# Layer-1 result write-back to the second gather table: two node tiles per DMA, with the completion counts adjusted

A Trainium2 kernel in raw Bass, reviewed for correctness before it was run.

## The reference

~~~python
import numpy as np
import jax
import jax.numpy as jnp
def _softmax(x, axis=-1):
    return jax.nn.softmax(x, axis=axis)
def _gelu(x):
    return jax.nn.gelu(x, approximate=True)
def _silu(x):
    return jax.nn.silu(x)
def _sigmoid(x):
    return jax.nn.sigmoid(x)
def _layernorm(x, axis=-1, eps=1e-05):
    m = jnp.mean(x, axis=axis, keepdims=True)
    v = jnp.var(x, axis=axis, keepdims=True)
    return (x - m) / jnp.sqrt(v + eps)
def _scatter_add(tgt, idx, src, axis=0):
    return tgt.at[idx].add(src)
def _segment_sum(src, seg, n):
    return jax.ops.segment_sum(src, seg, n)
kernel_name = 'mk_gps_d1_gnn_r8_0906a6'
def setup_inputs(seed: int=0):
    np.random.seed(seed)
    _w = jnp.asarray
    def _rec_inputs():
        import jax
        import jax.numpy as jnp
        _gk = jax.random.key(seed)
        x = -5.39e-05 + 0.9998 * jax.random.normal(jax.random.fold_in(_gk, 1), (12500, 256), jnp.float32)
        _s = jax.random.randint(jax.random.fold_in(_gk, 2), (100000,), 0, 12500, jnp.int32)
        _d = jax.random.randint(jax.random.fold_in(_gk, 3), (100000,), 0, 12500, jnp.int32)
        _loop = jnp.arange(12500, dtype=jnp.int32)
        src = jnp.concatenate([_s, _d, _loop])
        dst = jnp.concatenate([_d, _s, _loop])
        _o = jnp.argsort(dst, stable=True)
        src = src[_o]
        dst = dst[_o]
        return (x, src, dst)
    x, src, dst = _rec_inputs()
    def _L0_gnn_setup():
        import jax, jax.numpy as jnp
        import numpy as np
        NUM_NODES = 12500
        IN_CH = 256
        HIDDEN = 128
        OUT_CH = 256
        NUM_EDGES = 400000
        def gcn_conv(x, W, b, src, dst, num_nodes):
            h = x @ W
            loop = jnp.arange(num_nodes, dtype=src.dtype)
            s = jnp.concatenate([src, loop])
            d = jnp.concatenate([dst, loop])
            deg = jax.ops.segment_sum(jnp.ones_like(d, dtype=h.dtype), d, num_segments=num_nodes)
            dinv = jnp.where(deg > 0, jax.lax.rsqrt(deg), 0.0)
            norm = dinv[s] * dinv[d]
            msg = h[s] * norm[:, None]
            out = jax.ops.segment_sum(msg, d, num_segments=num_nodes)
            return out + b
        key = jax.random.key(seed)
        k1, k2, k3, k4 = jax.random.split(key, 4)
        edge_index = jax.random.randint(k1, (2, NUM_EDGES), 0, NUM_NODES, dtype=jnp.int64)
        node_features = jax.random.normal(k2, (NUM_NODES, IN_CH), dtype=jnp.float32)
        W1 = jax.random.normal(k3, (IN_CH, HIDDEN), dtype=jnp.float32) * (1.0 / np.sqrt(IN_CH))
        b1 = jnp.zeros((HIDDEN,), dtype=jnp.float32)
        W2 = jax.random.normal(k4, (HIDDEN, OUT_CH), dtype=jnp.float32) * (1.0 / np.sqrt(HIDDEN))
        b2 = jnp.zeros((OUT_CH,), dtype=jnp.float32)
        return {'node_features': node_features, 'W1': W1, 'b1': b1, 'W2': W2, 'b2': b2, 'edge_index': edge_index}
    _L0_gnn_all = _L0_gnn_setup()
    _L0_gnn_in = {k: v for k, v in _L0_gnn_all.items() if k in ('W1', 'b1', 'W2', 'b2')}
    del _L0_gnn_all
    def _L0_mix_setup():
        import jax, jax.numpy as jnp
        import numpy as np
        BN_EPS = 1e-05
        key = jax.random.key(seed)
        ks = jax.random.split(key, 4)
        B, N, D = (8, 1024, 256)
        outD = 256
        s = 1.0 / np.sqrt(D)
        return {'feature': jax.random.normal(ks[0], (B, N, D), dtype=jnp.float32), 'W_qk': jax.random.normal(ks[1], (2, D, D), dtype=jnp.float32) * s, 'b_qk': jnp.zeros((2, D), dtype=jnp.float32), 'W_v': jax.random.normal(ks[2], (D, outD), dtype=jnp.float32) * s, 'b_v': jnp.zeros((outD,), dtype=jnp.float32), 'gamma': jnp.ones((D,), dtype=jnp.float32), 'beta': jnp.zeros((D,), dtype=jnp.float32)}
    _L0_mix_all = _L0_mix_setup()
    _L0_mix_in = {k: v for k, v in _L0_mix_all.items() if k in ('W_qk', 'b_qk', 'W_v', 'b_v', 'gamma', 'beta')}
    del _L0_mix_all
    def _L0_ffn_setup():
        import jax, jax.numpy as jnp
        import numpy as np
        B, S, D = (8, 512, 256)
        H = 4 * D
        CAPACITY = 0.5
        key = jax.random.key(seed)
        ks = jax.random.split(key, 6)
        x = jax.random.normal(ks[0], (B, S, D), dtype=jnp.float32)
        attention_mask = jnp.zeros((B, 1, 1, S), dtype=jnp.float32)
        wr = jax.random.normal(ks[1], (D, 1), dtype=jnp.float32) * 0.02
        br = jnp.zeros((1,), dtype=jnp.float32)
        w1 = jax.random.normal(ks[2], (D, H), dtype=jnp.float32) * 0.02
        b1 = jnp.zeros((H,), dtype=jnp.float32)
        w2 = jax.random.normal(ks[3], (H, D), dtype=jnp.float32) * 0.02
        b2 = jnp.zeros((D,), dtype=jnp.float32)
        return {'x': x, 'attention_mask': attention_mask, 'wr': wr, 'br': br, 'w1': w1, 'b1': b1, 'w2': w2, 'b2': b2}
    _L0_ffn_all = _L0_ffn_setup()
    _L0_ffn_in = {k: v for k, v in _L0_ffn_all.items() if k in ('attention_mask', 'wr', 'br', 'w1', 'b1', 'w2', 'b2')}
    del _L0_ffn_all
    return {'x': x, 'src': src, 'dst': dst, 'L0_gnn_W1': _L0_gnn_in['W1'], 'L0_gnn_b1': _L0_gnn_in['b1'], 'L0_gnn_W2': _L0_gnn_in['W2'], 'L0_gnn_b2': _L0_gnn_in['b2'], 'L0_mix_W_qk': _L0_mix_in['W_qk'], 'L0_mix_b_qk': _L0_mix_in['b_qk'], 'L0_mix_W_v': _L0_mix_in['W_v'], 'L0_mix_b_v': _L0_mix_in['b_v'], 'L0_mix_gamma': _L0_mix_in['gamma'], 'L0_mix_beta': _L0_mix_in['beta'], 'L0_ffn_attention_mask': _L0_ffn_in['attention_mask'], 'L0_ffn_wr': _L0_ffn_in['wr'], 'L0_ffn_br': _L0_ffn_in['br'], 'L0_ffn_w1': _L0_ffn_in['w1'], 'L0_ffn_b1': _L0_ffn_in['b1'], 'L0_ffn_w2': _L0_ffn_in['w2'], 'L0_ffn_b2': _L0_ffn_in['b2']}
def reference(x, src, dst, L0_gnn_W1, L0_gnn_b1, L0_gnn_W2, L0_gnn_b2, L0_mix_W_qk, L0_mix_b_qk, L0_mix_W_v, L0_mix_b_v, L0_mix_gamma, L0_mix_beta, L0_ffn_attention_mask, L0_ffn_wr, L0_ffn_br, L0_ffn_w1, L0_ffn_b1, L0_ffn_w2, L0_ffn_b2):
    import jax
    import jax.numpy as jnp
    def _L0_gnn_ref(node_features, W1, b1, W2, b2, edge_index):
        import jax, jax.numpy as jnp
        import numpy as np
        NUM_NODES = 12500
        IN_CH = 256
        HIDDEN = 128
        OUT_CH = 256
        NUM_EDGES = 400000
        def gcn_conv(x, W, b, src, dst, num_nodes):
            h = x @ W
            loop = jnp.arange(num_nodes, dtype=src.dtype)
            s = jnp.concatenate([src, loop])
            d = jnp.concatenate([dst, loop])
            deg = jax.ops.segment_sum(jnp.ones_like(d, dtype=h.dtype), d, num_segments=num_nodes)
            dinv = jnp.where(deg > 0, jax.lax.rsqrt(deg), 0.0)
            norm = dinv[s] * dinv[d]
            msg = h[s] * norm[:, None]
            out = jax.ops.segment_sum(msg, d, num_segments=num_nodes)
            return out + b
        src, dst = (edge_index[0], edge_index[1])
        x = gcn_conv(node_features, W1, b1, src, dst, NUM_NODES)
        x = jax.nn.relu(x)
        x = gcn_conv(x, W2, b2, src, dst, NUM_NODES)
        return x
    def _L0_mix_ref(feature, W_qk, b_qk, W_v, b_v, gamma, beta):
        import jax, jax.numpy as jnp
        import numpy as np
        BN_EPS = 1e-05
        QK = jnp.einsum('bnd,kde->bkne', feature, W_qk) + b_qk[None, :, None, :]
        value = jnp.einsum('bnd,de->bne', feature, W_v) + b_v
        query = QK[:, 0]
        key = QK[:, 1]
        sm = jax.nn.softmax(key, axis=1)
        lam = jnp.einsum('bnd,bne->bde', sm, value)
        mean = jnp.mean(lam, axis=(0, 2), keepdims=True)
        var = jnp.var(lam, axis=(0, 2), keepdims=True)
        bn = (lam - mean) * jax.lax.rsqrt(var + BN_EPS)
        bn = bn * gamma[None, :, None] + beta[None, :, None]
        return jnp.einsum('bnd,bde->bne', query, bn)
    def _L0_ffn_ref(x, attention_mask, wr, br, w1, b1, w2, b2):
        import jax, jax.numpy as jnp
        import numpy as np
        B, S, D = (8, 512, 256)
        H = 4 * D
        CAPACITY = 0.5
        b, s, d = x.shape
        weights = (jnp.einsum('bsd,do->bso', x, wr) + br)[..., 0]
        k = max(1, int(CAPACITY * s))
        kk = k - 1 if k > 1 else 1
        _, idx = jax.lax.top_k(weights, k)
        sel_idx = idx[:, :kk]
        sel = jnp.take_along_axis(x, sel_idx[:, :, None], axis=1)
        h = jax.nn.gelu(jnp.einsum('bkd,dh->bkh', sel, w1) + b1)
        y = jnp.einsum('bkh,hd->bkd', h, w2) + b2
        w_sel = jnp.take_along_axis(weights, sel_idx, axis=1)
        y = y * w_sel[..., None]
        batch_idx = jnp.arange(b)[:, None]
        processed = jnp.zeros_like(x).at[batch_idx, sel_idx].set(y)
        return processed + x
    edge_index = jnp.stack([src, dst])
    xn = _layernorm(x, axis=-1)
    x = x + _L0_gnn_ref(xn, L0_gnn_W1, L0_gnn_b1, L0_gnn_W2, L0_gnn_b2, edge_index) + _L0_mix_ref(xn[None], L0_mix_W_qk, L0_mix_b_qk, L0_mix_W_v, L0_mix_b_v, L0_mix_gamma, L0_mix_beta)[0]
    x = x + _L0_ffn_ref(_layernorm(x, axis=-1)[None], L0_ffn_attention_mask, L0_ffn_wr, L0_ffn_br, L0_ffn_w1, L0_ffn_b1, L0_ffn_w2, L0_ffn_b2)[0]
    return x
_drawn_inputs = setup_inputs
def setup_inputs(seed=0):
    import zlib
    import numpy as np
    out = dict(_drawn_inputs(seed))
    spreads = {'L0_gnn_b1': (0.0, 0.8),
     'L0_gnn_b2': (0.0, 0.8),
     'L0_mix_b_qk': (0.0, 0.1),
     'L0_mix_b_v': (0.0, 0.1),
     'L0_mix_gamma': (1.0, 0.2),
     'L0_mix_beta': (0.0, 0.1),
     'L0_ffn_b1': (0.0, 0.8),
     'L0_ffn_b2': (0.0, 0.8)}
    factors = {'L0_gnn_W1': 8.0, 'L0_gnn_W2': 7.446, 'L0_ffn_wr': 8.0, 'L0_ffn_w1': 8.0, 'L0_ffn_w2': 8.0}
    for name, (base, spread) in spreads.items():
        noise = np.random.default_rng([zlib.crc32(name.encode()), seed]).standard_normal(out[name].shape)
        drawn = base * np.exp(spread * noise) if base else spread * noise
        out[name] = jnp.asarray(drawn.astype(out[name].dtype))
    for name, factor in factors.items():
        out[name] = (out[name] * factor).astype(out[name].dtype)
    return out
~~~

## The kernel before

This version passed the check below.

Parts that the change does not touch are left out, as marked.

~~~python
import concourse.bass as bass
from concourse import mybir
from contextlib import ExitStack
import math
def gps_layer_kernel(nc, x, src, dst, W1, b1, W2, b2, W_qk, b_qk, W_v, b_v, gamma, beta, attention_mask, wr, br,
                     w1, fb1, w2, fb2, out):
    f32, bf16, i32, i16 = mybir.dt.float32, mybir.dt.bfloat16, mybir.dt.int32, mybir.dt.int16
    ALU, ACT, AX = mybir.AluOpType, mybir.ActivationFunctionType, mybir.AxisListType
    ds = bass.ds
    P = 128
    N, D = x.shape
    F = W1.shape[1]
    HID = w1.shape[1]
    E = src.shape[0]
    TILES = math.ceil(N / P)
    TWOS = TILES // 2
    LAST = N - (TILES - 1) * P
    KD, KH = D // P, HID // P
    HALF = 8
    PAIR = 2 * HALF
    PAIRS = 4 * math.ceil(math.ceil(E / (PAIR * P)) / 4)
    SUB = 32
    SUBS = P // SUB
    WIN = 12
    UNIT = 2
    OH_BUFS = 4
    LANE = 2
    XT_BUFS = 3
    LEAD = 2
    H1_SLOTS = 4
    SETS = 4
    ROW = PAIR * P
    CHUNKS = PAIRS * PAIR
    EDGES_IN_LAST = E - (PAIRS - 1) * ROW
    PAD_NODE = TILES * P - 1
    LAST_CHUNKS = math.ceil(EDGES_IN_LAST / P)
    GROUP = 14
    GROUPS = TILES // GROUP
    DEG_GROUPS = 4
    UNITS = PAIRS // UNIT // DEG_GROUPS
    ALL_UNITS = PAIRS // UNIT
    LANES = UNIT * PAIR // LANE
    TABLE1_PARTS = [(g * GROUP, (g + 1) * GROUP) for g in range(GROUPS - 1)]
    TABLE1_PARTS += [(TILES - GROUP, TILES - GROUP // 2), (TILES - GROUP // 2, TILES)]
    CTL_TILE = 4 * ROW // F
    KSEL = max(1, int(0.5 * N)) - 1
    EPS = 1e-5
    assert D == KD * P and F == P and HID == KH * P and GROUPS * GROUP == TILES and PAIRS <= P
    assert DEG_GROUPS * UNITS * UNIT == PAIRS and 1 < DEG_GROUPS < GROUPS - 2
    assert LEAD < XT_BUFS and 4 * ROW + 26 * PAIRS <= F * TILES and UNITS <= GROUP and ALL_UNITS % 2 == 0 and UNITS + GROUP <= ALL_UNITS and SUB >= WIN
    assert 0 < EDGES_IN_LAST <= ROW and PAD_NODE >= N and 2 * TWOS == TILES and 2 < TWOS
    assert HALF < LAST_CHUNKS and PAIRS % 2 == 0 and TILES // 2 + 1 < PAIRS // 2 - 1
    ctx = ExitStack()
    with ctx:
        def sb(name, shape, dt=f32):
            return ctx.enter_context(nc.sbuf_tensor(name, shape, dt))
        def sem(name):
            return ctx.enter_context(nc.semaphore(name))
        table = [nc.dram_tensor(f"table{i}", [TILES * P, F], f32).ap() for i in range(2)]
        base_rows = nc.dram_tensor("base_rows", [TILES * P, D], f32).ap()
        xs = sb("xs", [P, TILES, D])
        acc = sb("acc", [P, TILES + 1, F])
        indices = sb("indices", [P, CHUNKS + 2 * SETS * PAIR])
        src_idx = indices[:, 0:CHUNKS // 2].bitcast(i16)
# ... lines 65 to 85 left out
        ARENA = 12160
# ... lines 87 to 131 left out
        ET = carve(KD, 2 * P)
        En = carve(2, KD, P)
        behind_En = at[0]
        GT = carve(KD, D, start=of_keys)
# ... lines 136 to 151 left out
        H = carve(KH, P)
# ... lines 153 to 158 left out
        BITS = 3
        CAND = (1 << BITS) - 1
        ROUNDS = [(b, min(BITS, 31 - b)) for b in range(0, 31, BITS)][::-1]
# ... lines 162 to 170 left out
        assert selection_end <= PAIR * F and PAIRS % 2 == 0
        accf = acc[:, 0:TILES, :].rearrange("p t f -> p (t f)")
        src_rows_i = accf[:, 0:ROW].bitcast(i32)
        src_rows = accf[:, ROW:2 * ROW]
        dst_rows_i = accf[:, 2 * ROW:3 * ROW].bitcast(i32)
        dst_rows = accf[:, 3 * ROW:4 * ROW]
        HG = GROUP // 2
        STEPS = TILES // HG
        acc_slots = TILES * F // (HG * D)
        arena_slots = (ARENA - selection_end) // (HG * D)
        SLOTS = acc_slots + 2 + arena_slots
        assert SLOTS == STEPS and indices.shape[1] == HG * D and folded.shape[1] == HG * D
        BY_ACT = 3
        STORED_BY_ACT = range(STEPS // 2 + 1, STEPS - 1, 2)
        ON_DVE = HG - BY_ACT
# ... lines 186 to 198 left out
        bank = [ctx.enter_context(nc.psum_tensor(f"bank{i}", [P, 512], f32)) for i in range(8)]
# ... lines 200 to 255 left out
        s_xfl = [sem(f"extra_visit_added{i}") for i in range(2)]
        s_fin = sem("table2_tile_ready")
        s_fin0 = sem("table2_tile_biased")
        s_tab2 = sem("table2_written")
        s_mxn = sem("mix_xn_ready")
        s_mT = sem("mix_xn_transposed")
# ... lines 262 to 303 left out
        base_t = base_rows.rearrange("(t p) d -> p t d", p=P)
        table_t = [t.rearrange("(t p) f -> p t f", p=P) for t in table]
        out_t = out[0:(TILES - 1) * P, :].rearrange("(t p) d -> p t d", p=P)
        def row(ap, n=P):
# ... lines 308 to 311 left out
        def within(eng, value, least, most):
            return eng.snap(nc.s_assert_within(value, least, most, skip_runtime_bounds_check_because=own_table))
        def control_words(engine_type, g, first, n):
            _, words = nc.values_load_multi_w_load_instructions(
                ctl[0:1, ds(g, 1), first:first + n].rearrange("p a c -> p (a c)"), engines=[engine_type], min_val=0,
                max_val=(1 << 31) - 1, skip_runtime_bounds_check_because=own_table)
            return words
        def places(eng, word):
            return [(within(eng, (word >> (16 * h + 7)) & (P - 1), 0, TILES - 1),
                     within(eng, (word >> (16 * h)) & (P - 1), 0, P - 1)) for h in range(2)]
        def next_turns(eng, word):
            return [within(eng, (word >> (16 + 8 * h)) & (P - 1), 0, P - 1) for h in range(2)]
        def stage(eng, word, k):
            rel = eng.snap(word >> (8 * k))
            return within(eng, rel & 0x7F, 0, TILES - 1), eng.snap((rel >> 7) & 1)
        def extra_steps(eng, engine_type, g, word):
            begin = nc.values_load(ctl[0:1, ds(g, 1), 3:4].rearrange("p a c -> p (a c)"), engines=[engine_type],
                                   min_val=0, max_val=2 * (TILES + 1) * PAIRS)
            begin = eng.snap(begin)
            windows = [within(eng, (word >> (8 * h)) & 0xFF, 1, TILES) for h in range(2)]
            return [(begin, windows[0]), (eng.snap(begin + windows[0] + 1), windows[1])]
        @block.sync
        def _(sp):
            sp.wait_ge(s_pad, 2)
            whole = (PAIRS - 1) // 16 * 16
            full = (PAIRS - 1) * ROW
            def load_edges(rows_i, e, landed):
                sp.dma_start(rows_i[0:whole, :], e[0:whole * ROW].rearrange("(p e) -> p e", e=ROW)).then_inc(landed, 16)
                sp.dma_start(rows_i[whole:PAIRS - 1, :],
                             e[whole * ROW:full].rearrange("(p e) -> p e", e=ROW)).then_inc(landed, 16)
                sp.dma_start(rows_i[PAIRS - 1:PAIRS, 0:EDGES_IN_LAST],
                             e[full:E].rearrange("(a e) -> a e", a=1)).then_inc(landed, 16)
            def load_x(g):
                tiles = slice(g * GROUP, min((g + 1) * GROUP, TILES - 1))
                sp.dma_start(xs[:, tiles, :], x_tiles[:, tiles, :]).then_inc(s_x[g], 16)
            load_edges(dst_rows_i, dst, s_dst)
            load_x(0)
            load_edges(src_rows_i, src, s_src)
            for g in range(1, GROUPS):
                load_x(g)
            sp.wait_ge(s_tail_zero, 1)
            sp.dma_start(xs[0:LAST, TILES - 1, :], x[(TILES - 1) * P:N, :]).then_inc(s_xtail, 16)
            sp.dma_start(gW2[:, :], W2).then_inc(s_small, 16)
            sp.dma_start(b1row[:, :], row(b1)).then_inc(s_small, 16)
            sp.dma_start(crow[:, :], row(b2)).then_inc(s_small, 16)
            sp.dma_start(wrrow[:, :], row(wr.rearrange("d o -> (d o)"))).then_inc(s_small, 16)
            sp.dma_start(fb2row[:, :], row(fb2)).then_inc(s_small, 16)
            sp.dma_start(brcol[:, :], row(br)).then_inc(s_small, 16)
            with nc.allow_non_contiguous_dma("per-partition biases"):
                sp.dma_start(fb1col[:, :], fb1.rearrange("(k p) -> p k", p=P)).then_inc(s_small, 16)
                sp.dma_start(sm[:, 8:10], gamma.rearrange("(k p) -> p k", p=P)).then_inc(s_small, 16)
                sp.dma_start(sm[:, 10:12], beta.rearrange("(k p) -> p k", p=P)).then_inc(s_small, 16)
                sp.dma_start(sm[:, 12:14], b_qk[0, :].rearrange("(k p) -> p k", p=P)).then_inc(s_small, 16)
                sp.dma_start(sm[:, 14:16], b_qk[1, :].rearrange("(k p) -> p k", p=P)).then_inc(s_small, 16)
            for first, past in TABLE1_PARTS:
                sp.wait_ge(s_hAe, past)
                sp.dma_start(table_t[0][:, first:past, :], acc[:, first:past, :]).then_inc(s_tab1, 16)
            with sp.Fori(0, TILES) as t:
                sp.wait_ge(s_fin, t + 1)
                sp.dma_start(table_t[1][:, ds(t, 1), :], acc[:, ds(t, 1), :]).then_inc(s_tab2, 16)
            sp.wait_ge(s_mixed, 1)
            sp.dma_start(fw1, w1.rearrange("(k p) h -> p k h", p=P)).then_inc(s_fw, 16)
            sp.dma_start(fw2, w2.rearrange("(k p) d -> p k d", p=P)).then_inc(s_fw, 16)
            sp.sem_inc(s_basew, 16)
            with sp.Fori(0, TILES) as t:
                sp.wait_ge(s_base, t + 1)
                sp.dma_start(base_t[:, ds(t, 1), :], base.rearrange("p (a d) -> p a d", a=1)).then_inc(s_basew, 16)
            sp.wait_ge(s_basew, 16 * (TILES + 1))
            def load_base(i):
                sp.dma_start(slots[i], base_t[:, i * HG:(i + 1) * HG, :]).then_inc(s_tl[i], 16)
            for i in range(acc_slots + 1):
                load_base(i)
            sp.wait_ge(s_part, 1)
            load_base(acc_slots + 1)
            sp.wait_ge(s_wd, TILES)
            for i in range(acc_slots + 2, SLOTS):
                load_base(i)
            for j in range(STEPS):
                if j in STORED_BY_ACT:
                    continue
                sp.wait_ge(s_tf, j + 1)
                if j < STEPS - 1:
                    sp.dma_start(out_t[:, j * HG:(j + 1) * HG, :], slots[j])\
                      .then_inc(s_to[j], 16)
                else:
                    sp.dma_start(out_t[:, j * HG:j * HG + ON_DVE, :], slots[j][:, 0:ON_DVE, :])\
                      .then_inc(s_to[j], 16)
                    sp.wait_ge(s_tf, j + 2)
                    sp.dma_start(out_t[:, j * HG + ON_DVE:TILES - 1, :], slots[j][:, ON_DVE:HG - 1, :])\
                      .then_inc(s_to[j], 16)
                    sp.dma_start(out[(TILES - 1) * P:N, :], slots[j][0:LAST, HG - 1, :])\
                      .then_inc(s_to[j], 16)
            for i in range(STEPS):
                sp.wait_ge(s_to[i], 16 if i < STEPS - 1 else 16 * 3)
        @block.gpsimd
        def _(pool):
            pool.memset(dst_rows_i[0:PAIRS, EDGES_IN_LAST:ROW], PAD_NODE).then_inc(s_pad, 1)
            pool.memset(src_rows_i[0:PAIRS, EDGES_IN_LAST:ROW], 0).then_inc(s_pad, 1)
            pool.memset(xs[:, TILES - 1, :], 0.0).then_inc(s_tail_zero, 1)
            pool.memset(ident[:, :], 0.0).then_inc(s_issue, 1)
            pool.wait_ge(s_issue, 1)
            pool.affine_select(out=ident[:, :], in_=ident[:, :], compare_op=ALU.not_equal, fill=1.0, base=0,
                               pattern=[[-1, P]], channel_multiplier=1).then_inc(s_const, 1)
            pool.iota(iota_n, [[1, P]], base=0, channel_multiplier=0,
                      allow_small_or_imprecise_dtypes=True).then_inc(s_const, 1)
            pool.memset(from_base[:, :], 1.0).then_inc(s_issue, 1)
            pool.memset(below_base[:, :], 1.0).then_inc(s_issue, 1)
            pool.wait_ge(s_issue, 3)
            pool.affine_select(out=from_base[:, :], in_=from_base[:, :], compare_op=ALU.is_ge, fill=0.0, base=1 - P,
                               pattern=[[1, P]], channel_multiplier=1).then_inc(s_masks, 1)
            pool.affine_select(out=below_base[:, :], in_=below_base[:, :], compare_op=ALU.is_ge, fill=0.0, base=P - 2,
                               pattern=[[-1, P]], channel_multiplier=-1).then_inc(s_masks, 1)
            pool.iota(steps32, [[1, SUBS * TILES]], base=0, channel_multiplier=0,
                      allow_small_or_imprecise_dtypes=True).then_inc(s_const, 1)
            pool.iota(lanes32, [[1, SUB], [0, LANE]], base=0, channel_multiplier=0,
                      allow_small_or_imprecise_dtypes=True).then_inc(s_issue, 1)
            pool.wait_ge(s_issue, 4)
            pool.tensor_copy(r_by_lane, lanes32)
            pool.tensor_scalar(q_by_lane, lanes32[:, 0:WIN * LANE], float(SUB), None, ALU.mult).then_inc(s_const, 1)
            pool.memset(mean_of, 1.0 / D).then_inc(s_const, 1)
            pool.wait_ge(s_src, 16 * 3)
            pool.tensor_copy(src_rows[0:PAIRS, :], src_rows_i[0:PAIRS, :]).then_inc(s_srcf, 1)
            sets = PAIRS // SETS
            def next_indices(gg):
                pool.tensor_copy(idx_now[:, gg % 2, :], src_idx[:, gg * SETS * PAIR:(gg + 1) * SETS * PAIR])\
                    .then_inc(s_idx, 1)
            def gather_layer(layer):
                for gg in range(sets):
                    pool.wait_ge(s_idx, layer * sets + gg + 1)
                    for i in range(SETS):
                        for h in range(2):
                            pool.wait_ge(s_sum[layer][h], gg * SETS + i + 1)
                            quarter = 2 * (i % 2) + h
                            real = HALF if gg * SETS + i < PAIRS - 1 else min(HALF, LAST_CHUNKS - h * HALF)
                            for k in range(real):
                                c = i * PAIR + h * HALF + k
                                pool.indirect_dma_start(
                                    ring[:, quarter * HALF + k, :], None, table[layer],
                                    bass.IndirectOffsetOnAxis(ap=idx_now[:, gg % 2, c:c + 1], axis=0),
                                ).then_inc(s_gath[quarter][k // 2], 16)
                        if i == 1 and gg + 1 < sets:
                            next_indices(gg + 1)
            pool.wait_ge(s_eTe, 2 * (PAIR // 4))
            next_indices(0)
            pool.wait_ge(s_tab1, 16 * len(TABLE1_PARTS))
            gather_layer(0)
            next_indices(0)
            pool.wait_ge(s_tab2, 16 * TILES)
            gather_layer(1)
        @block.scalar
        def _(act):
            act.dma_start(gW1[:, :, :], W1.rearrange("(k p) f -> p k f", p=P)).then_inc(s_w1, 16)
            for e in range(2):
                for b in range(PAIR // 4):
                    i = e * (PAIR // 4) + b
                    act.wait_ge(s_eT, i + 1)
                    view = bank[i % 2][:, 0:4 * PAIRS].rearrange("p (c g) -> p g c", g=PAIRS)
                    to = (dst_of if e == 0 else src_idx)[:, 0:CHUNKS].rearrange("p (g c) -> p g c", c=PAIR)
                    act.activation(to[:, :, 4 * b:4 * b + 4], view, ACT.Copy).then_inc(s_eTe, 1)
            def evacuate_x(n):
                act.wait_ge(s_TA, n + 1)
                if n >= XT_BUFS:
                    act.wait_ge(s_hA, n - XT_BUFS + 1)
                act.activation(xTA[:, n % XT_BUFS, :], bank[n % XT_BUFS][:, 0:D], ACT.Copy).then_inc(s_TAe, 1)
            def evacuate_h1(n):
                act.wait_ge(s_hA, n + 1)
                if n % GROUP == 0:
                    act.wait_ge(s_both, n // GROUP + 1)
                if n == CTL_TILE:
                    act.wait_ge(s_ctl, 1)
                act.activation(acc[:, n, :], h1_slot(n), ACT.Copy, scale=both[:, n:n + 1]).then_inc(s_hAe, 1)
            def deviations(g):
                act.wait_ge(s_mvA, g + 1)
                act.activation(rstd[:, g * GROUP:(g + 1) * GROUP], ssq, ACT.Sqrt, bias=epscol[:, 0:1],
                               scale=1.0 / D).then_inc(s_sdA, 1)
            deviations(0)
            act.wait_ge(s_deg, 1)
            for j in range(SUBS):
                last = act.activation(dinv[j * SUB:(j + 1) * SUB, :], pDeg[0:SUB, j:SUBS * TILES:SUBS], ACT.Sqrt, bias=1.0)
            last.then_inc(s_sq, 1)
            behind = LEAD + 1
            for n in range(TILES + behind):
                if n < TILES:
                    evacuate_x(n)
                if n >= behind:
                    evacuate_h1(n - behind)
                    if (n - behind) % GROUP == GROUP // 3 and (n - behind) // GROUP + 1 < GROUPS:
                        deviations((n - behind) // GROUP + 1)
            act.wait_ge(s_small, 16 * 11)
            act.wait_ge(s_tab1, 16 * len(TABLE1_PARTS))
            act.dma_start(Wk, W_qk[1].rearrange("(k p) e -> p k e", p=P)).then_inc(s_mz, 16)
            act.dma_start(Wv, W_v.rearrange("(k p) e -> p k e", p=P)).then_inc(s_mz, 16)
            act.dma_start(bvrow, row(b_v)).then_inc(s_mz, 16)
            def mix(t, n):
                act.wait_ge(s_mG, t + 1)
                for j in range(2):
                    tile = 2 * t + j if isinstance(t, int) else act.snap(t * 2 + j)
                    last = act.activation(xn[:, j, :], xs[:, ds(tile, 1), :].rearrange("p a d -> p (a d)"), ACT.Identity,
                                          bias=nmr[:, ds(tile, 1)], scale=rstd[:, ds(tile, 1)])
                last.then_inc(s_mxn, 1)
                act.wait_ge(s_mT, t + 1)
# ... lines 513 to 520 left out
                act.activation(En.rearrange("p j k n -> p (j k n)"), pE[:, :], ACT.Copy).then_inc(s_mEe, 1)
            with act.Fori(0, TWOS - 1) as t:
                mix(t, 2 * P)
            mix(TWOS - 1, P + LAST)
            act.wait_ge(s_mG, TWOS + 1)
            act.dma_start(Wq, W_qk[0].rearrange("(k p) e -> p k e", p=P)).then_inc(s_wq, 16)
            for i, (dsts, srcs) in enumerate(((GT, pT), (WqT, pK))):
# ... lines 528 to 534 left out
            def ff_xn(t):
                act.activation(xnD, xs[:, ds(t, 1), :].rearrange("p a d -> p (a d)"), ACT.Identity,
                               bias=nmr[:, ds(t, 1)], scale=rstd[:, ds(t, 1)]).then_inc(s_dxn, 1)
            def ff_of_tile(t, following):
                act.wait_ge(s_dT, t + 1)
# ... lines 540 to 552 left out
            ff_xn(0)
            with act.Fori(0, TILES - 1) as t:
                ff_of_tile(t, act.snap(t + 1))
            ff_of_tile(TILES - 1, None)
            act.wait_ge(s_sel, 1)
# ... lines 558 to 565 left out
        def _(pe):
# ... lines 567 to 616 left out
            def first_columns(g):
# ... lines 618 to 622 left out
                for w in words:
                    w = pe.snap(w)
                    for col in (w & 0xFFF, w >> 12):
                        cols.append(pe.snap(nc.s_assert_within(
                            pe.snap(col), 0, SUBS * TILES - 1,
                            skip_runtime_bounds_check_because="the kernel's own table of columns holds no other")))
                return cols[g * UNITS % 2:]
            def degrees_of_unit(u, col):
                pe.wait_ge(s_oh, u + 1)
                window = pDeg[0:SUB, ds(col, WIN)]
                for c in range(UNIT * PAIR):
                    r = oh_r[:, u % OH_BUFS, c // LANE, :].rearrange("p (n c) -> p n c", c=LANE)[:, :, c % LANE]
# ... lines 635 to 655 left out
            with pe.Else():
                degrees_in_full(0, True, False)
                with pe.Fori(1, PAIRS - 1) as gg:
                    degrees_in_full(gg, False, False)
                degrees_in_full(PAIRS - 1, False, True)
# ... lines 661 to 667 left out
            def held(value):
                return value if isinstance(value, int) else pe.snap(value)
            def missing(quarter, k):
                of_last = quarter * HALF - PAIR + k
# ... lines 672 to 690 left out
            def extra_visits(layer, gg1, g, par, word, last_pair=False):
                with pe.If(word > 0):
                    for h, (begin, windows) in enumerate(extra_steps(pe, mybir.EngineType.PE, g, word)):
                        with pe.Fori(0, windows) as i:
                            pe.wait_ge(s_xS[layer], begin + i + 1)
                            sum_half(layer, 2 * par + h, gg1, {}, last_pair).then_inc(s_xsum[layer], 1)
# ... lines 697 to 731 left out
            def pair_of_layer_1(gg, par, mixing, last_pair=False):
# ... lines 733 to 743 left out
                else:
                    visit(0, gg1, g1, 2 * par, {}, last_pair)
                    visit(0, gg1, g1, 2 * par + 1, {}, last_pair)
            with pe.Fori(0, TILES // 2) as gg:
                for par in range(2):
                    pair_of_layer_1(gg, par, True)
# ... lines 750 to 777 left out
            last.then_inc(s_m1, 1)
            with pe.Fori(TILES // 2 + 1, PAIRS // 2 - 1) as gg:
                for par in range(2):
                    pair_of_layer_1(gg, par, False)
# ... lines 782 to 827 left out
            def pair_of_layer_2(gg, par, last_pair=False):
# ... lines 829 to 840 left out
                of_tile(f0, ff_hidden, t0, 1)
            with pe.Fori(0, PAIRS // 2 - 1) as gg:
                for par in range(2):
                    pair_of_layer_2(gg, par)
# ... lines 845 to 851 left out
            with pe.If(tend + 1 < TILES):
                with pe.Fori(tend, TILES - 1) as t:
                    ff_1(t)
                    ff_mixed(t)
# ... lines 856 to 876 left out
        def _(dve):
# ... lines 878 to 975 left out
            def in_full(gg, first):
                for par in range(2):
                    if not first:
                        dve.wait_ge(s_ohu, gg * 2 + par - 1)
                    one_hots(((wide_r[:, par], r16, SUB), (wide_q[:, par], q32, SUBS * TILES)),
                             ds(gg * PAIR + par * HALF, HALF), HALF)
            def control_table():
                link(dve.tensor_copy(tiles_i, rrow[:, 0:2, :]))
# ... lines 984 to 1036 left out
            with dve.Else():
# ... lines 1038 to 1040 left out
                in_full(0, True)
                with dve.Fori(1, PAIRS) as gg:
                    in_full(gg, False)
                for n in range(GROUP):
                    stats_of_tile(n)
            sums_of_stats(dve.memset(acc[:, TILES, :], 0.0))
            dve.wait_ge(s_sq, 1)
            link(dve.reciprocal(dinv[:, :], dinv[:, :]))
# ... lines 1049 to 1068 left out
            def build(layer, par, g, h, turn, base):
                return dve.scalar_tensor_tensor(
                    S_of(layer, par, h), bc(dst_of[:, ds(g * PAIR + h * HALF, HALF)].rearrange("p (c a) -> p c a", a=1), [P, HALF, P]),
                    base, bc(ramp2[:, ds(turn, P)].rearrange("p (a n) -> p a n", a=1), [P, HALF, P]),
                    ALU.subtract, ALU.is_equal)
            def build_main(layer, par, g, h, turn):
                build(layer, par, g, h, turn, base_col[:, ds(g * 2 + h, 1)]).then_inc(s_S[layer][h], 1)
            def add(layer, par, h, t, turn):
                for k, mask in enumerate((from_base, below_base)):
                    a = acc[:, ds(t + k, 1), :].rearrange("p a f -> p (a f)")
                    last = dve.scalar_tensor_tensor(a, visit_sum(layer, par, h), mask[:, ds(turn, 1)], a, ALU.mult, ALU.add)
                return last
            def add_main(layer, par, h, place, g3):
                dve.wait_ge(s_sum[layer][h], g3)
                add(layer, par, h, *place).then_inc(s_fl[layer][h], 1)
            def extra_visits(layer, par, g, at_places, word):
                with dve.If(word > 0):
                    for h, (begin, windows) in enumerate(extra_steps(dve, mybir.EngineType.DVE, g, word)):
                        tile, turn = at_places[h]
                        base = sm[:, 61:62]
                        dve.tensor_copy(base, base_col[:, ds(g * 2 + h, 1)]).then_inc(s_xb[layer], 1)
                        dve.wait_ge(s_xb[layer], begin + 1)
                        dve.sem_inc(s_passed, 1)
                        with dve.Fori(0, windows) as i:
                            build(layer, par, g, h, turn, base).then_inc(s_xS[layer], 1)
                            dve.wait_ge(s_xsum[layer], begin + i + 1)
# ... lines 1095 to 1108 left out
            def finish_layer_1(t):
                a = acc[:, ds(t, 1), :].rearrange("p a f -> p (a f)")
                di = dinv[:, ds(t, 1)]
                dve.scalar_tensor_tensor(a, a, di, b1row[:, :], ALU.mult, ALU.add).then_inc(s_fin0, 1)
                dve.wait_ge(s_fin0, t + 1)
                dve.tensor_scalar(a, a, 0.0, di, ALU.max, ALU.mult).then_inc(s_fin, 1)
            def mix_1(t, n):
                k = [0]
# ... lines 1117 to 1129 left out
            def mix_3(t):
# ... lines 1131 to 1138 left out
                last.then_inc(s_mu, 1)
            def pair_of_layer_1(g, par, two, n, before, last=False):
                g1, g2, g3 = (g + 1, g + 2, g + 3) if isinstance(g, int) else [dve.snap(g + i) for i in (1, 2, 3)]
                now, flags, extra = control_words(mybir.EngineType.DVE, g, 0, 3)
                at_places = places(dve, now)
# ... lines 1144 to 1155 left out
                if n is not None:
                    mix_1(two, n)
                dve.wait_ge(s_fl[0][0], g1)
                add_main(0, par, 1, at_places[1], g3)
# ... lines 1160 to 1165 left out
            pair_of_layer_1(1, 1, None, None, None)
            with dve.Fori(1, TWOS - 1) as two:
                pair_of_layer_1(dve.snap(two * 2), 0, two, 2 * P, two - 1)
                pair_of_layer_1(dve.snap(two * 2 + 1), 1, None, None, None)
            mix_3(TWOS - 2)
            dve.memset(ET[:, :, P + LAST:2 * P], 0.0)
            pair_of_layer_1(TILES - 2, 0, TWOS - 1, P + LAST, None)
            pair_of_layer_1(TILES - 1, 1, None, None, None)
            mix_3(TWOS - 1)
            dve.wait_ge(s_mu, TWOS)
            link(dve.reciprocal(sm[:, 18:20], sm[:, 18:20]))
            for c in range(KD):
                last = dve.tensor_scalar(Gs[:, c, :], Gs[:, c, :], sm[:, 18 + c:19 + c], None, ALU.mult)
            last.then_inc(s_m3, 1)
            dve.wait_ge(s_m1, 3)
            dve.tensor_copy(bqb, bc(sm[:, 12:14].rearrange("p (k a) -> p k a", a=1), [P, KD, P]))
            link(dve.tensor_tensor(lam, pE[:, :].rearrange("p (c d) -> p c d", c=KD),
                                   bc(bvrow.rearrange("p (a d) -> p a d", a=1), [P, KD, D]), ALU.add))
            for c in range(KD):
                link(dve.bn_stats(stats2[:, c, :], lam[:, c, :]))
                link(dve.bn_aggr(mv[:, :], stats2[:, c, :]))
                dve.tensor_copy(sm[:, 36 + c:37 + c], mv[:, 0:1])
                link(dve.tensor_copy(sm[:, 32 + c:33 + c], mv[:, 1:2]))
            dve.sem_inc(s_m3, 1)
            pair_of_layer_1(TILES, 0, None, None, None)
            dve.wait_ge(s_m2, 3)
            link(dve.reciprocal(sm[:, 34:36], sm[:, 34:36]))
            link(dve.tensor_tensor(sm[:, 34:36], sm[:, 34:36], sm[:, 8:10], ALU.mult))
            link(dve.tensor_tensor(sm[:, 36:38], sm[:, 36:38], sm[:, 34:36], ALU.mult))
            link(dve.tensor_tensor(sm[:, 36:38], sm[:, 10:12], sm[:, 36:38], ALU.subtract))
            for c in range(KD):
                last = dve.tensor_scalar(lam[:, c, :], lam[:, c, :], sm[:, 34 + c:35 + c], sm[:, 36 + c:37 + c],
                                         ALU.mult, ALU.add)
            last.then_inc(s_m3, 1)
            pair_of_layer_1(TILES + 1, 1, None, None, None)
            dve.wait_ge(s_m1, 5)
            dve.wait_ge(s_m2, 4)
            dve.tensor_tensor(crow[:, :], crow[:, :], pT[:, 0:D], ALU.add).then_inc(s_mixed, 1)
            with dve.Fori((TILES + 2) // 2, PAIRS // 2 - 1) as two:
                for par in range(2):
                    pair_of_layer_1(dve.snap(two * 2 + par), par, None, None, None)
            for g in range(PAIRS - 2, PAIRS):
                pair_of_layer_1(g, g % 2, None, None, None, last=True)
            flags, = control_words(mybir.EngineType.DVE, PAIRS, 1, 1)
            tend, _ = stage(dve, flags, 0)
            dve.wait_ge(s_fl[0][1], PAIRS)
            builds_of_pair(1, 0)
            with dve.Fori(tend, TILES) as t:
                finish_layer_1(t)
            dve.wait_ge(s_tab2, 16 * TILES)
            class Chain:
                PER = 7
                def __init__(self, k=0):
                    self.k = k
                def step(self, t, ins):
                    self.k += 1
                    assert self.k <= Chain.PER
                    ins.then_inc(s_dch, 1)
                    dve.wait_ge(s_dch, t * Chain.PER + self.k)
            def ff_1(t, ch):
                ch.step(t, dve.tensor_scalar(aggs, acc[:, ds(t, 1), :].rearrange("p a f -> p (a f)"), dinv[:, ds(t, 1)],
                                             None, ALU.mult))
                dve.sem_inc(s_aggs, 1)
                ch.step(t, dve.tensor_tensor(x1, xs[:, ds(t, 1), :].rearrange("p a f -> p (a f)"), crow[:, :],
                                             ALU.add))
                dve.sem_inc(s_passed, 1)
            def ff_norm(t, ch):
                dve.wait_ge(s_y1, t + 1)
                ch.step(t, dve.tensor_tensor(x1, x1, pY1[:, 0:D], ALU.add))
                ch.step(t, dve.bn_stats(stats[:, :], x1))
                dve.sem_inc(s_passed, 1)
                dve.bn_aggr(mv[:, :], stats[:, :]).then_inc(s_var, 1)
                dve.wait_ge(s_sd, t + 1)
                ch.step(t, dve.reciprocal(sm[:, 41:42], sm[:, 40:41]))
                dve.tensor_scalar(ln, x1, mv[:, 0:1], sm[:, 41:42], ALU.subtract, ALU.mult).then_inc(s_ln, 1)
            def ff_route(t, ch):
                dve.wait_ge(s_ln, t + 1)
                dve.wait_ge(s_basew, t * 16 + 16)
                dve.tensor_tensor(base, x1, ln, ALU.add).then_inc(s_base, 1)
                dve.wait_ge(s_base, t + 1)
                ch.step(t, dve.tensor_tensor_reduce(out=x1, in0=ln, in1=wrrow[:, :], scale=1.0, scalar=0.0,
                                                    op0=ALU.mult, op1=ALU.add, accum_out=sm[:, 42:43]))
                ch.step(t, dve.tensor_tensor(sm[:, 43:44], sm[:, 42:43], brcol[:, :], ALU.add))
                dve.tensor_copy(wts[:, ds(t, 1)], sm[:, 43:44])
                assert ch.k == Chain.PER
            def ff_3(t):
                rows = xs[:, ds(t, 1), :].rearrange("p a f -> p (a f)")
                dve.wait_ge(s_y, t + 1)
                dve.tensor_tensor(rows, pY[:, 0:D], fb2row[:, :], ALU.add).then_inc(s_yb, 1)
                dve.wait_ge(s_yb, t + 1)
                dve.tensor_scalar(rows, rows, sm[:, 43:44], None, ALU.mult).then_inc(s_wd, 1)
            def ff_route_and_3(t):
                ff_route(t, Chain(Chain.PER - 2))
                ff_3(t)
            def pair_of_layer_2(g, last=False):
                g1, g3 = (g + 1, g + 3) if isinstance(g, int) else (dve.snap(g + 1), dve.snap(g + 3))
                now, flags, extra = control_words(mybir.EngineType.DVE, g, 0, 3)
                at_places, turns = places(dve, now), next_turns(dve, flags)
                (t0, f0), (t1, f1) = (stage(dve, flags, k) for k in range(2))
# ... lines 1265 to 1292 left out
            pair_of_layer_2(0)
            with dve.Fori(1, PAIRS - 1) as g:
                pair_of_layer_2(g)
            prepare_selection()
# ... lines 1297 to 1310 left out
            with dve.If(tend + 1 < TILES):
                with dve.Fori(tend + 1, TILES) as t:
                    leftover(t, t - 1)
            key, add_bits, rb = (sm[:, c:c + 1] for c in (52, 53, 54))
# ... lines 1315 to 1376 left out
_INS = ['x', 'src', 'dst', 'L0_gnn_W1', 'L0_gnn_b1', 'L0_gnn_W2', 'L0_gnn_b2', 'L0_mix_W_qk', 'L0_mix_b_qk',
        'L0_mix_W_v', 'L0_mix_b_v', 'L0_mix_gamma', 'L0_mix_beta', 'L0_ffn_attention_mask', 'L0_ffn_wr', 'L0_ffn_br',
        'L0_ffn_w1', 'L0_ffn_b1', 'L0_ffn_w2', 'L0_ffn_b2']
_OUTS = [((12500, 256), 'float32')]
def kernel(**inputs):
    import numpy as _np
    import concourse.bacc as _bacc
    from concourse import mybir as _mybir
    from concourse.bass_utils import run_bass_kernel_spmd as _run
    nc = _bacc.Bacc("TRN2", target_bir_lowering=False, num_devices=1, dynamic_dma_scratch_size=8192)
    arrays, args = {}, []
    for name in _INS:
        a = _np.ascontiguousarray(inputs[name])
        arrays[f"in_{name}_dram"] = a
        args.append(nc.dram_tensor(f"in_{name}_dram", a.shape, _mybir.dt.from_np(a.dtype), kind="ExternalInput").ap())
    for i, (shape, dtype) in enumerate(_OUTS):
        dt = _mybir.dt.from_np(_np.dtype(dtype))
        args.append(nc.dram_tensor(f"out_{i}_dram", shape, dt, kind="ExternalOutput").ap())
# ... lines 1395 to 1399 left out
~~~

## The change

The finished layer-1 tiles are copied from `acc` to the second DRAM table, which the layer-2 gathers read. The new version sends two adjacent tiles per DMA, so SP issues 49 transfers of 128 KiB instead of 98 of 64 KiB and pays the fixed cost of a DMA half as often. Each trip waits until both tiles of its pair are finished. The two consumers of `s_tab2` wait for the smaller total.

~~~diff
--- before.py
+++ after.py
@@ -365,11 +365,12 @@
                 sp.dma_start(sm[:, 14:16], b_qk[1, :].rearrange("(k p) -> p k", p=P)).then_inc(s_small, 16)
             for first, past in TABLE1_PARTS:
                 sp.wait_ge(s_hAe, past)
                 sp.dma_start(table_t[0][:, first:past, :], acc[:, first:past, :]).then_inc(s_tab1, 16)
-            with sp.Fori(0, TILES) as t:
-                sp.wait_ge(s_fin, t + 1)
-                sp.dma_start(table_t[1][:, ds(t, 1), :], acc[:, ds(t, 1), :]).then_inc(s_tab2, 16)
+            with sp.Fori(0, TWOS) as two:
+                t = sp.snap(two * 2)
+                sp.wait_ge(s_fin, t + 2)
+                sp.dma_start(table_t[1][:, ds(t, 2), :], acc[:, ds(t, 2), :]).then_inc(s_tab2, 16)
             sp.wait_ge(s_mixed, 1)
             sp.dma_start(fw1, w1.rearrange("(k p) h -> p k h", p=P)).then_inc(s_fw, 16)
             sp.dma_start(fw2, w2.rearrange("(k p) d -> p k d", p=P)).then_inc(s_fw, 16)
             sp.sem_inc(s_basew, 16)
@@ -455,9 +456,9 @@
             next_indices(0)
             pool.wait_ge(s_tab1, 16 * len(TABLE1_PARTS))
             gather_layer(0)
             next_indices(0)
-            pool.wait_ge(s_tab2, 16 * TILES)
+            pool.wait_ge(s_tab2, 16 * TWOS)
             gather_layer(1)
         @block.scalar
         def _(act):
             act.dma_start(gW1[:, :, :], W1.rearrange("(k p) f -> p k f", p=P)).then_inc(s_w1, 16)
@@ -1211,9 +1212,9 @@
             dve.wait_ge(s_fl[0][1], PAIRS)
             builds_of_pair(1, 0)
             with dve.Fori(tend, TILES) as t:
                 finish_layer_1(t)
-            dve.wait_ge(s_tab2, 16 * TILES)
+            dve.wait_ge(s_tab2, 16 * TWOS)
             class Chain:
                 PER = 7
                 def __init__(self, k=0):
                     self.k = k
~~~

## The check

The check is the build for the chip, then a run in the instruction-level simulator with its race detector on. The run must end, and the outputs must be finite and agree with the reference within bounds. The ways it can end:

A. it passes
B. a data race: two accesses to the same memory (SBUF, PSUM or DRAM) that nothing orders, a PSUM bank conflict among them
C. a semaphore race: a wait that different increments can meet, or an increment or clear that is not ordered with a wait and can change what the wait sees
D. deadlock or hang: instructions wait on each other for ever, whether the build finds the cycle, the simulator stops, or the run times out
E. NaN or inf turns up in an output or on the way
F. wrong values: finite, but they differ from the reference by more than the check allows
G. a read of memory that was never written or still holds another tile's data, or an access out of bounds
H. the build refuses the kernel: no space, an operand or instruction that the hardware rules do not allow, or a check of the builder such as low-precision accumulation
I. the chip stops the program with an error

## The review, before the run

Sizes first. N = 12500 and P = 128 give TILES = 98 and TWOS = 49, and the kernel asserts `2 * TWOS == TILES`, so no odd tile is left over. E = 212500 and ROW = 2048 give PAIRS = 104.

**Coverage and bounds.** `two` runs 0..48, so `t = sp.snap(two * 2)` takes 0, 2, ..., 96. `ds(t, 2)` covers tiles 0..97, each exactly once. The last slice ends at 98. `table_t[1]` has 98 tiles and `acc` has TILES + 1 = 99, so both sides stay inside. The build must also derive 96 as the largest `t`. Snapped products of loop variables already serve as slice starts, as in `act.snap(t * 2 + j)` for `xs` and `dve.snap(two * 2)`. `act.snap(t + 1)` reaches the exact last tile of `xs`, so snapping keeps a tight range.

**DMA shape.** Source and destination are both [128, 2, 128] fp32. The DRAM side is partition step F, tile step P*F and a contiguous run of 512 bytes. The static `TABLE1_PARTS` copies use this same layout with 7 or 14 tiles. The partition dimension stays outermost and the descriptor count is tiny. Dynamic slices longer than one also exist already, for example `ds(gg * PAIR + par * HALF, HALF)`.

**`s_fin`, DVE to SP.** `finish_layer_1` adds one per tile, in ascending order; its own `dve.wait_ge(s_fin0, t + 1)` depends on that order. A value of t + 2 therefore means that tiles 0..t+1 have been biased, clamped and scaled. The wait `sp.wait_ge(s_fin, t + 2)` covers both tiles of the slice. Waiting for t + 1 would have raced on the second tile. The last wait asks for 98, and the tail loop `dve.Fori(tend, TILES)` completes exactly 98 finishes. Only DVE increments in the shown code, so no other increment can meet the wait.

**`acc` while the DMA reads it.** `add` writes tiles `t + k` for k = 0, 1, so a visit also touches the next tile. A tile must therefore be finished only after its last visit. The old version already needed this, because its DMA could start right after the finish of tile t. The new read starts later and is held by the same final wait, so any write to a finished tile before that wait would already have raced. Nothing rewrites a finished tile between its own finish and that of its neighbour.

**`s_tab2`, SP to Pool and DVE.** There are 49 DMAs of 16 increments each, 784 in total. Pool waits for `16 * TWOS` = 784 before `gather_layer(1)`, and DVE waits for the same number before layer 2 modifies `acc`. Both wait for the full total, so overlapping DMAs cannot meet the wait early. The old 1568 would have hung both engines, and both shown waits were changed.

**Cycles.** DVE waits for `s_tab2` only after its tail loop has finished every tile. Nothing in the shown layer-1 path waits for a single table-2 DMA, so holding an even tile until its odd neighbour is done closes no loop. SP still leaves its loop only once `s_fin` has reached 98. The `fw1` and `fw2` loads that follow `s_mixed` therefore keep their old order against layer 1.

**Numerics and initialisation.** The same bytes reach the same table rows, padding rows of tile 97 included. No arithmetic changes, and the gathers start only after all 49 writes have landed.

**Least trusted place.** The elided parts of the ACT, PE and DVE programs could hold another wait on `s_tab2` with the old count. PE works from gathered rows in `ring`, which carry their own `s_gath` semaphores, and ACT has no visible reason to watch the table write. The full-total DVE wait makes a per-tile wait later in the code pointless. The second doubt is the builder's handling of a dynamic two-tile slice in a DMA. The static form and the existing one-tile dynamic form speak for it.

Chances: A 0.91, B 0.02, C 0.01, D 0.03, E 0.003, F 0.007, G 0.005, H 0.014, I 0.001.

Forecast: A

## The result

The version passed the check. It also gave the right result on a Trainium2 chip.

## Which parts matter

Each of these was run through the same check:

- the change without its part at lines 369 to 371 (from `with sp.Fori(0, TILES) as t:`) of the kernel before: failed with a semaphore race ("SemaphoreRace: Pool (I-5463) waits for semaphore $183 table2_written >= 784, which can be met by SP (I-113) (incremented it to 16), SP (I-113) (incremented it to 32), SP (I-113) (incremented it to 48), SP (I-113) (incremented it to 64), SP (I-113) (incremented it to 80), SP (I-113) (incremented it to 96), SP (I-113) (incremented it to 112), SP (I-113) (incremented it to 128), SP (I-113) (incremented it to 144), SP (I-113) (incremented it to 160), SP (I-113) (incremented it to 176), SP (I-113) (incremented it to 192), SP (I-113) (incremented it to 208), S")
- the change without its part at lines 459 to 459 (from `pool.wait_ge(s_tab2, 16 * TILES)`) of the kernel before: deadlocked ("DeadlockException: Deadlock detected! / simulate(): machine quiescent with 10 timeline(s) still parked — deadlock: /   core 0 I-11323: parked on SemWait { wait: SyncWait { sync_type: semaphore, id: 205, ant_name: Some("ff_first_transposed"), wait_mode: sem_ge_reg, wait_value: None, wait_reg: Some("Activation_tmp_11320") }, receive_overhead_ns: 8 }")
- the change without its part at lines 1215 to 1215 (from `dve.wait_ge(s_tab2, 16 * TILES)`) of the kernel before: deadlocked ("DeadlockException: Deadlock detected! / simulate(): machine quiescent with 6 timeline(s) still parked — deadlock: /   core 0 I-11323: parked on SemWait { wait: SyncWait { sync_type: semaphore, id: 205, ant_name: Some("ff_first_transposed"), wait_mode: sem_ge_reg, wait_value: None, wait_reg: Some("Activation_tmp_11320") }, receive_overhead_ns: 8 }")

## Why

The change alters the size of one producer's step, and every number that depends on that step moved with it. With TILES = 98 and TWOS = 49, three places carry the risk.

**The wait before each two-tile read.** DVE finishes tiles one at a time, and the second operation carries the increment: `dve.tensor_scalar(a, a, 0.0, di, ALU.max, ALU.mult).then_inc(s_fin, 1)`. Tiles finish in ascending order, so `s_fin` at t + 2 means tiles 0 to t + 1 are final. SP reads `acc[:, ds(t, 2), :]` only after `sp.wait_ge(s_fin, t + 2)`, so both tiles are covered. Keeping the old `t + 1` would have left the second tile's last writes unordered with the DMA (not run). In the last trip `two` is 48 and `t` is 96. The wait asks for 98, which the tail loop `dve.Fori(tend, TILES)` reaches, and the slice ends at tile 97.

**The total on `s_tab2`.** There are 49 DMAs of 16, so 784. Both consumers ask for exactly `16 * TWOS` = 784. The Trainium skill, page "DMA: Bandwidth & Descriptors", says that a DMA's increments arrive engine by engine, and that DMAs sharing one semaphore can fill an intermediate count between them. A wait for the whole sum avoids this, because nothing short of all the increments reaches it.

The run without the SP part shows the opposite case. The old loop issues 98 DMAs, 1568 in all, while Pool waits for 784. The tool stopped with "SemaphoreRace: Pool (I-5463) waits for semaphore $183 table2_written >= 784". The wait was now halfway up the count, and it did not mean the table was complete. Whether wrong rows would also have been gathered is not shown.

**Both consumers.** In Pool's code, `pool.wait_ge(s_tab2, 16 * TILES)` stands directly before `gather_layer(1)`. On SP the DMA loop comes before `sp.wait_ge(s_mixed, 1)`. With only that Pool wait left at 1568, SP's loop ends with the semaphore at 784 and nothing else shown raises it. Pool never starts the layer-2 gathers, and the run deadlocked with 10 timelines parked.

In DVE's code, the wait stands after the tail loop and before `pair_of_layer_2(0)`. Left at 1568, it again asks SP for increments that its finished loop does not supply. DVE never reaches `pair_of_layer_2(0)`, and that run deadlocked with 6 timelines parked.

Both printed messages name I-11323, parked on `ff_first_transposed` with a value held in an Activation register. The messages as printed do not show the Pool or DVE wait itself. The counts 784 and 1568 make the `s_tab2` wait the origin, and the Activation wait is one further down.

No cycle arises in the full change. DVE's wait comes after it has finished every tile, so SP's wait for the odd tile of a pair cannot block the finish it needs.

The same DVE wait keeps layer 2 from writing `acc` while DMAs still read it. What the elided code does with `s_tab2`, if anything, is not shown, and only the pass speaks for it. The intended saving in fixed DMA cost is not settled, as no time is shown. Why the two deadlocks park different numbers of timelines is not settled either.

## On a chip

A simulator pass leaves open how the 49 transfers, which may overlap, land on real DMA engines, which the Trainium skill's page "DMA: Bandwidth & Descriptors" describes as finishing independently. Here the version also gave the right result on a Trainium2 chip, and both shown waits ask for the full total. Nothing shown says whether it is faster.

## The review in hindsight

The forecast A was right. The deciding step was the count: "There are 49 DMAs of 16 increments each, 784 in total", set against both waits, together with the check that `t + 2` covers the second tile of the slice.

The review's side remark that "The old 1568 would have hung both engines" is borne out for each consumer separately. Leaving either wait unchanged deadlocked the run.

The review did not work out the mirror case, an unchanged SP loop against the smaller waits. The run shows that this case ends as a semaphore race instead of a hang.

Its least trusted place, another wait on `s_tab2` with the old count in elided code, is closed by the pass for the code that ran. A wait for 1568 on a semaphore that ends at 784 could not have been met. Its second doubt, a dynamic two-tile slice in a DMA, is closed too, because the kernel built and ran.

## What to carry to other kernels

When DMAs are merged, recount the semaphore's total and change every consumer with it. In these runs a consumer left at the old, larger total hung, and a producer left at the old, finer step turned the waits into intermediate values and raised a semaphore race. Where several DMAs in flight together share one semaphore, let a wait for their data count all of them. When reading a deadlock report, compare the totals of the changed semaphore first, since the parked instruction that is printed may be further down the chain.
